# A change to a kernel

A Trainium2 kernel in Tile for eight cores. Each change is traced through the code before it is run; then its result is given, and at the end why.

## The reference

~~~python
import numpy as np
import jax
import jax.numpy as jnp
def _softmax(x, axis=-1):
    return jax.nn.softmax(x, axis=axis)
def _gelu(x):
    return jax.nn.gelu(x, approximate=True)
def _silu(x):
    return jax.nn.silu(x)
def _sigmoid(x):
    return jax.nn.sigmoid(x)
def _layernorm(x, axis=-1, eps=1e-05):
    m = jnp.mean(x, axis=axis, keepdims=True)
    v = jnp.var(x, axis=axis, keepdims=True)
    return (x - m) / jnp.sqrt(v + eps)
def _scatter_add(tgt, idx, src, axis=0):
    return tgt.at[idx].add(src)
def _segment_sum(src, seg, n):
    return jax.ops.segment_sum(src, seg, n)
kernel_name = 'mk_adj_ffn_d1_adj_r2_ceccd5'
def setup_float32(seed: int=0):
    np.random.seed(seed)
    _w = jnp.asarray
    def _rec_inputs():
        import jax
        import jax.numpy as jnp
        _gk = jax.random.key(0)
        x = -0.0002928 + 1 * jax.random.normal(jax.random.fold_in(_gk, 1), (16, 512, 128), jnp.float32)
        _a = jax.random.bernoulli(jax.random.fold_in(_gk, 2), 0.03125, (16, 512, 512))
        _a = jnp.logical_or(_a, jnp.swapaxes(_a, -1, -2))
        _a = jnp.logical_or(_a, jnp.eye(512, dtype=bool))
        _af = _a.astype(jnp.float32)
        _af = _af * jax.random.uniform(jax.random.fold_in(_gk, 3), (16, 512, 512), jnp.float32, 0.05, 1)
        adj = _af
        return (x, adj)
    x, adj = _rec_inputs()
    def _L0_gnn_setup():
        import jax, jax.numpy as jnp
        import numpy as np
        key = jax.random.key(0)
        k1, k2, k3, k4 = jax.random.split(key, 4)
        B, N, F_in, F_out = (8, 1024, 128, 128)
        x = jax.random.normal(k1, (B, N, F_in), dtype=jnp.float32)
        adj = jax.random.uniform(k2, (B, N, N), dtype=jnp.float32)
        stdv = 1.0 / np.sqrt(F_out)
        weight = jax.random.uniform(k3, (F_in, F_out), dtype=jnp.float32, minval=-stdv, maxval=stdv)
        bias = jax.random.uniform(k4, (F_out,), dtype=jnp.float32, minval=-stdv, maxval=stdv)
        return {'x': x, 'adj': adj, 'weight': weight, 'bias': bias}
    _L0_gnn_all = _L0_gnn_setup()
    _L0_gnn_in = {k: v for k, v in _L0_gnn_all.items() if k in ('weight', 'bias')}
    del _L0_gnn_all
    def _L0_ffn_setup():
        import jax, jax.numpy as jnp
        import numpy as np
        TOP_K = 2
        LN_EPS = 1e-05
        key = jax.random.key(0)
        ks = jax.random.split(key, 8)
        B, S, D, E, H = (16, 512, 128, 8, 512)
        x = jax.random.normal(ks[0], (B, S, D), dtype=jnp.float32)
        Wr = jax.random.normal(ks[1], (D, E), dtype=jnp.float32) * 0.1
        br = jnp.zeros((E,), dtype=jnp.float32)
        ln_g = jnp.ones((E, D), dtype=jnp.float32)
        ln_b = jnp.zeros((E, D), dtype=jnp.float32)
        W1 = jax.random.normal(ks[2], (E, D, H), dtype=jnp.float32) * (1.0 / np.sqrt(D))
        b1 = jnp.zeros((E, H), dtype=jnp.float32)
        W2 = jax.random.normal(ks[3], (E, H, D), dtype=jnp.float32) * (1.0 / np.sqrt(H))
        b2 = jnp.zeros((E, D), dtype=jnp.float32)
        return {'x': x, 'Wr': Wr, 'br': br, 'ln_g': ln_g, 'ln_b': ln_b, 'W1': W1, 'b1': b1, 'W2': W2, 'b2': b2}
    _L0_ffn_all = _L0_ffn_setup()
    _L0_ffn_in = {k: v for k, v in _L0_ffn_all.items() if k in ('Wr', 'br', 'ln_g', 'ln_b', 'W1', 'b1', 'W2', 'b2')}
    del _L0_ffn_all
    return {'x': x, 'adj': adj, 'L0_gnn_weight': _L0_gnn_in['weight'], 'L0_gnn_bias': _L0_gnn_in['bias'], 'L0_ffn_Wr': _L0_ffn_in['Wr'], 'L0_ffn_br': _L0_ffn_in['br'], 'L0_ffn_ln_g': _L0_ffn_in['ln_g'], 'L0_ffn_ln_b': _L0_ffn_in['ln_b'], 'L0_ffn_W1': _L0_ffn_in['W1'], 'L0_ffn_b1': _L0_ffn_in['b1'], 'L0_ffn_W2': _L0_ffn_in['W2'], 'L0_ffn_b2': _L0_ffn_in['b2']}
def reference_float32(x, adj, L0_gnn_weight, L0_gnn_bias, L0_ffn_Wr, L0_ffn_br, L0_ffn_ln_g, L0_ffn_ln_b, L0_ffn_W1, L0_ffn_b1, L0_ffn_W2, L0_ffn_b2):
    import jax
    import jax.numpy as jnp
    def _L0_gnn_ref(x, adj, weight, bias):
        import jax, jax.numpy as jnp
        import numpy as np
        support = jnp.einsum('bni,io->bno', x, weight)
        out = jnp.einsum('bnm,bmo->bno', adj, support)
        return out + bias
    def _L0_ffn_ref(x, Wr, br, ln_g, ln_b, W1, b1, W2, b2):
        import jax, jax.numpy as jnp
        import numpy as np
        TOP_K = 2
        LN_EPS = 1e-05
        B, S, D = x.shape
        N = B * S
        xt = x.reshape(N, D)
        logits = xt @ Wr + br
        probs = jax.nn.softmax(logits, axis=-1)
        top_p, top_idx = jax.lax.top_k(probs, TOP_K)
        weights = top_p / top_p.sum(axis=-1, keepdims=True)
        mu = xt.mean(axis=-1, keepdims=True)
        var = ((xt - mu) ** 2).mean(axis=-1, keepdims=True)
        xn = (xt - mu) * jax.lax.rsqrt(var + LN_EPS)
        xe = xn[None, :, :] * ln_g[:, None, :] + ln_b[:, None, :]
        h = jax.nn.gelu(jnp.einsum('end,edh->enh', xe, W1) + b1[:, None, :], approximate=False)
        y = jnp.einsum('enh,ehd->end', h, W2) + b2[:, None, :]
        y_tok = jnp.transpose(y, (1, 0, 2))
        sel = jnp.take_along_axis(y_tok, top_idx[:, :, None], axis=1)
        out = (weights[:, :, None] * sel).sum(axis=1)
        return out.reshape(B, S, D)
    x = x + _L0_gnn_ref(_layernorm(x, axis=-1), adj, L0_gnn_weight, L0_gnn_bias)
    x = x + _L0_ffn_ref(_layernorm(x, axis=-1), L0_ffn_Wr, L0_ffn_br, L0_ffn_ln_g, L0_ffn_ln_b, L0_ffn_W1, L0_ffn_b1, L0_ffn_W2, L0_ffn_b2)
    return x
_drawn_inputs = setup_float32
def setup_float32(seed=0):
    import zlib
    import numpy as np
    out = dict(_drawn_inputs(seed))
    spreads = {'L0_ffn_br': (0.0, 0.1),
     'L0_ffn_ln_g': (1.0, 0.2),
     'L0_ffn_ln_b': (0.0, 0.355),
     'L0_ffn_b1': (0.0, 0.357),
     'L0_ffn_b2': (0.0, 0.1)}
    factors = {}
    for name, (base, spread) in spreads.items():
        noise = np.random.default_rng([zlib.crc32(name.encode()), seed]).standard_normal(out[name].shape)
        drawn = base * np.exp(spread * noise) if base else spread * noise
        out[name] = jnp.asarray(drawn.astype(out[name].dtype))
    for name, factor in factors.items():
        out[name] = (out[name] * factor).astype(out[name].dtype)
    return out
def setup_inputs():
    return {k: jnp.asarray(v).astype(jnp.bfloat16) for k, v in setup_float32(0).items()}
def reference(**inputs):
    out = reference_float32(**{k: v.astype(jnp.float32) for k, v in inputs.items()})
    return jax.tree.map(lambda v: v.astype(jnp.bfloat16), out)
~~~

## The kernel

This version passes the check below.

~~~python
import numpy as np
import concourse.bass as bass
import concourse.tile as tile
from concourse import mybir
from concourse.replica_groups import get_cc_xor_peer_info
BF = mybir.dt.bfloat16
F32 = mybir.dt.float32
ALU = mybir.AluOpType
ACTF = mybir.ActivationFunctionType
AX = mybir.AxisListType
EPS = 1e-5
E, D, H, NT, NB = 8, 128, 512, 4, 2
def input_shard_spec():
    ax = ("core_a", "core_b", "hbm")
    return {"x": (ax, None, None), "adj": (ax, None, None)}
def bc(ap, dims):
    return bass.AP(tensor=ap.tensor, offset=ap.offset, ap=dims)
def kernel(tc, ins, outs):
    nc = tc.nc
    ins = {k: v[tuple(slice(None) for _ in v.shape)] for k, v in ins.items()}
    x, adj, out = ins["x"], ins["adj"], outs[0][:, :, :]
    ident_np = np.eye(128, dtype=np.float32)
    m_np = np.eye(128, dtype=np.float32)
    m_np[127, :] = -1.0
    m_np[:, 127] = 0.0
    ident_d = nc.inline_tensor(ident_np, name="ident_c")
    m_d = nc.inline_tensor(m_np, name="m_c")
    import contextlib
    with contextlib.ExitStack() as st:
        cp = st.enter_context(tc.sbuf_pool(name="cp", bufs=1))
        wk = st.enter_context(tc.sbuf_pool(name="wk", bufs=2))
        hp = st.enter_context(tc.sbuf_pool(name="hp", bufs=3))
        psA = st.enter_context(tc.psum_pool(name="psA", bufs=2))
        psH = st.enter_context(tc.psum_pool(name="psH", bufs=2))
        psY = st.enter_context(tc.psum_pool(name="psY", bufs=2))
        xA = cp.tile([128, NB, NT, D], BF, name="xA")
        adjT = [cp.tile([128, NT, 512], BF, name=f"adjT{b}") for b in range(NB)]
        xT = cp.tile([128, 1, NB * 512], BF, name="xT")
        WT = cp.tile([128, 1, D], BF, name="WT")
        xB = cp.tile([128, NB, NT, D], BF, name="xB")
        W = cp.tile([128, D], BF, name="W")
        Wr = cp.tile([128, E], BF, name="Wr")
        biasb = cp.tile([128, D], BF, name="biasb")
        biasc = cp.tile([128, 1], BF, name="biasc")
        brb = cp.tile([128, E], BF, name="brb")
        gT = cp.tile([128, E], BF, name="gT")
        bT = cp.tile([128, E], BF, name="bT")
        W1 = cp.tile([128, E, H], BF, name="W1")
        W2 = cp.tile([128, E, NT, D], BF, name="W2")
        b1p = cp.tile([128, E, H], BF, name="b1p")
        b2 = cp.tile([E, D], BF, name="b2")
        ident = cp.tile([128, 128], BF, name="ident")
        Mc = cp.tile([128, 128], BF, name="Mc")
        nc.sync.dma_start(out=xA[:, 0], in_=x[0].rearrange("(t p) d -> p t d", p=128))
        nc.scalar.dma_start(out=W[:], in_=ins["L0_gnn_weight"][:, :])
        nc.gpsimd.dma_start(out=ident[:], in_=ident_d[:])
        nc.gpsimd.dma_start(out=Mc[:], in_=m_d[:])
        nc.sync.dma_start_transpose(out=adjT[0][:], in_=adj[0])
        nc.sync.dma_start(out=xA[:, 1], in_=x[1].rearrange("(t p) d -> p t d", p=128))
        nc.sync.dma_start_transpose(out=WT[:], in_=ins["L0_gnn_weight"][:, :])
        nc.sync.dma_start_transpose(out=xT[:], in_=x.rearrange("b n d -> (b n) d"))
        nc.sync.dma_start_transpose(out=adjT[1][:], in_=adj[1])
        nc.scalar.dma_start(out=Wr[:], in_=ins["L0_ffn_Wr"][:, :])
        nc.scalar.dma_start(out=xB[:], in_=x.rearrange("b (p t) d -> p b t d", t=NT))
        bias = ins["L0_gnn_bias"]
        nc.gpsimd.dma_start(out=biasb[:], in_=bias[None, :].broadcast_to([128, D]))
        nc.gpsimd.dma_start(out=biasc[:], in_=bias[:, None])
        nc.gpsimd.dma_start(out=brb[:], in_=ins["L0_ffn_br"][None, :].broadcast_to([128, E]))
        with nc.allow_non_contiguous_dma("small transposed loads"):
            nc.gpsimd.dma_start(out=gT[:], in_=ins["L0_ffn_ln_g"].rearrange("e d -> d e"))
            nc.gpsimd.dma_start(out=bT[:], in_=ins["L0_ffn_ln_b"].rearrange("e d -> d e"))
        nc.gpsimd.dma_start(out=b2[:], in_=ins["L0_ffn_b2"][:, :])
        nc.scalar.dma_start(out=W1[:], in_=ins["L0_ffn_W1"].rearrange("e d h -> d e h"))
        nc.scalar.dma_start(out=W2[:], in_=ins["L0_ffn_W2"].rearrange("e (p c) d -> p e c d", c=NT))
        mhalf = cp.tile([128, NT], F32, name="mhalf")
        nc.gpsimd.memset(mhalf[:], -0.5)
        ones = cp.tile([128, 128], BF, name="ones")
        nc.gpsimd.memset(ones[:], 1.0)
        nc.gpsimd.memset(b1p[:], 0.0)
        nc.gpsimd.dma_start(out=b1p[127:128], in_=ins["L0_ffn_b1"][None, :, :])
        xn = [cp.tile([128, NT, D], BF, name=f"xn{b}") for b in range(NB)]
        for b in range(NB):
            nc.gpsimd.memset(xn[b][:, :, 127:128], 1.0)
        wwp = psA.tile([128, 32], F32, name="wwp", tag="pa")
        nc.tensor.matmul(wwp[:, 0:8], lhsT=WT[:, 0, :], rhs=Wr[:], start=True, stop=True)
        nc.tensor.matmul(wwp[:, 8:16], lhsT=ones[:], rhs=Wr[:], start=True, stop=True)
        nc.tensor.matmul(wwp[:, 16:24], lhsT=biasc[:, 0:1].broadcast_to([128, 128]), rhs=Wr[:], start=True, stop=True)
        wwh = cp.tile([128, E], BF, name="wwh")
        wwl = cp.tile([128, E], BF, name="wwl")
        cst = cp.tile([128, 16], F32, name="cst")
        nc.vector.tensor_copy(wwh[:], wwp[:, 0:8])
        nc.vector.tensor_tensor(wwl[:], wwp[:, 0:8], wwh[:], op=ALU.subtract)
        nc.vector.tensor_copy(cst[:], wwp[:, 8:24])
        W1f = cp.tile([128, E, NT, D], BF, name="W1f")
        L = cp.tile([128, E, 128], BF, name="L")
        def fold(e):
            nc.gpsimd.tensor_scalar(L[:, e, :], Mc[:], gT[:, e : e + 1], None, op0=ALU.mult)
            nc.gpsimd.tensor_copy(L[:, e, 127:128], bT[:, e : e + 1])
            ps = psY.tile([128, H], F32, name="fps", tag="py")
            nc.tensor.matmul(ps[:], lhsT=L[:, e, :], rhs=W1[:, e, :], start=True, stop=False)
            nc.tensor.matmul(ps[:], lhsT=ident[:], rhs=b1p[:, e, :], start=False, stop=True)
            nc.scalar.copy(W1f[:, e].rearrange("p c q -> p q c"), ps[:].rearrange("p (q c) -> p q c", c=NT))
        xb = cp.tile([128, NB, NT, D], F32, name="xb")
        nc.gpsimd.tensor_tensor(
            xb[:].rearrange("p b t d -> p (b t) d"), xB[:].rearrange("p b t d -> p (b t) d"),
            biasb[:].unsqueeze(1).broadcast_to([128, NB * NT, D]), op=ALU.add)
        def ln_stats(src_tiles):
            st_ = wk.tile([128, NT, 6], F32, name="bst")
            mv = wk.tile([128, NT, 2], F32, name="mv")
            for t in range(NT):
                nc.vector.bn_stats(st_[:, t], src_tiles(t))
            for t in range(NT):
                nc.vector.bn_aggr(mv[:, t], st_[:, t])
            r = wk.tile([128, NT], F32, name="r")
            ve = wk.tile([128, NT], F32, name="ve")
            nc.gpsimd.tensor_scalar(ve[:], mv[:, :, 1], EPS, None, op0=ALU.add)
            nc.gpsimd.tensor_tensor(r[:], ve[:], mhalf[:], op=ALU.pow)
            return mv, r
        x2 = [cp.tile([128, NT, D], F32, name=f"x2_{b}") for b in range(NB)]
        xnT = [cp.tile([128, 512], BF, name=f"xnT{b}") for b in range(NB)]
        G = [cp.tile([128, NT, E], F32, name=f"G{b}") for b in range(NB)]
        fin = [cp.tile([128, NT, D], BF, name=f"fin{b}") for b in range(NB)]
        acc = [cp.tile([128, NT, D], F32, name=f"acc{b}") for b in range(NB)]
        def phase_a(b):
            mv, r = ln_stats(lambda t: xA[:, b, t, :])
            xn0 = wk.tile([128, NT, D], BF, name="xn0")
            for t in range(NT):
                nc.vector.tensor_scalar(xn0[:, t], xA[:, b, t], mv[:, t, 0:1], r[:, t : t + 1],
                                        op0=ALU.subtract, op1=ALU.mult)
            zp = psA.tile([128, 512], F32, name="zp", tag="pa")
            for t in range(NT):
                nc.tensor.matmul(zp[:], lhsT=xn0[:, t], rhs=adjT[b][:, t, :], start=(t == 0), stop=(t == NT - 1))
            zT = wk.tile([128, 512], BF, name="zT")
            nc.vector.tensor_copy(zT[:], zp[:])
            zTv = zT[:].rearrange("p (q t) -> p t q", t=NT)
            xTv = xT[:, 0, b * 512 : (b + 1) * 512].rearrange("p (q t) -> p t q", t=NT)
            gp = psA.tile([128, NT, D], F32, name="gp", tag="pa")
            lg = psA.tile([128, NT, E], F32, name="lg", tag="pa")
            for t in range(NT):
                nc.tensor.matmul(gp[:, t], lhsT=zTv[:, t], rhs=W[:], start=True, stop=True)
            for t in range(NT):
                nc.tensor.matmul(lg[:, t], lhsT=zTv[:, t], rhs=wwh[:], start=True, stop=False)
                nc.tensor.matmul(lg[:, t], lhsT=zTv[:, t], rhs=wwl[:], start=False, stop=False)
                nc.tensor.matmul(lg[:, t], lhsT=xTv[:, t], rhs=Wr[:], start=False, stop=True)
            nc.vector.tensor_tensor(x2[b][:], gp[:], xb[:, b], op=ALU.add)
            mv2, r2 = ln_stats(lambda t: x2[b][:, t, :])
            u = wk.tile([128, NT], F32, name="u")
            nc.gpsimd.tensor_tensor(u[:], r2[:], r2[:], op=ALU.mult)
            nc.gpsimd.tensor_scalar(u[:], u[:], -EPS, 1.0 + EPS, op0=ALU.mult, op1=ALU.add)
            nc.gpsimd.tensor_tensor(u[:], u[:], mhalf[:], op=ALU.pow)
            nc.gpsimd.tensor_tensor(u[:], u[:], r2[:], op=ALU.mult)
            for t in range(NT):
                nc.vector.tensor_scalar(xn[b][:, t, 0:127], x2[b][:, t, 0:127], mv2[:, t, 0:1], u[:, t : t + 1],
                                        op0=ALU.subtract, op1=ALU.mult)
            rl = wk.tile([128, NT, E], F32, name="rl")
            t1 = wk.tile([128, NT, E], F32, name="t1")
            nc.vector.tensor_tensor(rl[:], lg[:], cst[:, 8:16].unsqueeze(1).broadcast_to([128, NT, E]), op=ALU.add)
            nc.vector.tensor_tensor(t1[:], cst[:, 0:8].unsqueeze(1).broadcast_to([128, NT, E]),
                                    mv2[:, :, 0:1].broadcast_to([128, NT, E]), op=ALU.mult)
            nc.vector.tensor_tensor(rl[:], rl[:], t1[:], op=ALU.subtract)
            nc.vector.tensor_tensor(rl[:], rl[:], r2[:].unsqueeze(2).broadcast_to([128, NT, E]), op=ALU.mult)
            nc.vector.tensor_tensor(rl[:], rl[:], brb[:].unsqueeze(1).broadcast_to([128, NT, E]), op=ALU.add)
            m8 = wk.tile([128, NT, 8], F32, name="m8")
            for t in range(NT):
                nc.vector.max(m8[:, t], rl[:, t])
            d12 = wk.tile([128, NT], F32, name="d12")
            nc.vector.tensor_tensor(d12[:], m8[:, :, 0], m8[:, :, 1], op=ALU.subtract)
            w12 = wk.tile([128, NT, 2], F32, name="w12")
            nc.scalar.activation(w12[:, :, 0], d12[:], ACTF.Tanh, scale=0.5)
            nc.scalar.activation(w12[:, :, 1], d12[:], ACTF.Tanh, scale=-0.5)
            nc.vector.tensor_scalar(w12[:], w12[:], 0.5, 0.5, op0=ALU.mult, op1=ALU.add)
            e1 = wk.tile([128, NT, E], F32, name="e1")
            e2 = wk.tile([128, NT, E], F32, name="e2")
            for k, ek in ((0, e1), (1, e2)):
                nc.vector.tensor_tensor(ek[:], rl[:], m8[:, :, k : k + 1].broadcast_to([128, NT, E]), op=ALU.is_equal)
                nc.vector.tensor_tensor(ek[:], ek[:], w12[:, :, k : k + 1].broadcast_to([128, NT, E]), op=ALU.mult)
            nc.vector.tensor_tensor(G[b][:], e1[:], e2[:], op=ALU.add)
            tp = psA.tile([128, 512], BF, name="tp", tag="pa")
            for t in range(NT):
                nc.tensor.transpose(tp[:, t * 128 : (t + 1) * 128], xn[b][:, t, :], ident[:])
            nc.vector.tensor_copy(xnT[b][:], tp[:])
            Gb = wk.tile([128, NT, E], BF, name="Gb")
            nc.gpsimd.tensor_copy(Gb[:], G[b][:])
            gtp = psA.tile([E, 512], BF, name="gtp", tag="pa")
            for t in range(NT):
                nc.tensor.transpose(gtp[:, t * 128 : (t + 1) * 128], Gb[:, t, :], ident[:])
            GT = wk.tile([E, 512], BF, name="GT")
            nc.vector.tensor_copy(GT[:], gtp[:])
            b2p = psA.tile([128, NT, D], F32, name="b2p", tag="pa")
            for t in range(NT):
                nc.tensor.matmul(b2p[:, t], lhsT=GT[:, t * 128 : (t + 1) * 128], rhs=b2[:], start=True, stop=True)
            nc.vector.tensor_tensor(acc[b][:], b2p[:], x2[b][:], op=ALU.add)
        def ffn(b, e):
            hs = []
            for hh in range(2):
                hps = psH.tile([128, 2, 512], F32, name="hps")
                for c in range(2):
                    nc.tensor.matmul(hps[:, c], lhsT=W1f[:, e, hh * 2 + c], rhs=xnT[b][:], start=True, stop=True)
                h = hp.tile([128, 2, 512], BF, name="h")
                nc.scalar.activation(h[:], hps[:], ACTF.Gelu)
                hs.append(h)
            yp = psY.tile([128, NT, D], F32, name="yp", tag="py")
            for t in range(NT):
                for c in range(NT):
                    nc.tensor.matmul(yp[:, t], lhsT=hs[c // 2][:, c % 2, t * 128 : (t + 1) * 128], rhs=W2[:, e, c],
                                     start=(c == 0), stop=(c == NT - 1))
            for t in range(NT):
                dst = fin[b] if e == E - 1 else acc[b]
                nc.vector.scalar_tensor_tensor(dst[:, t], yp[:, t], G[b][:, t, e : e + 1], acc[b][:, t],
                                               op0=ALU.mult, op1=ALU.add)
        recv = [cp.tile([128, 7, NT, D], BF, name=f"recv{b}") for b in range(NB)]
        for e in range(E):
            fold(e)
        phase_a(0)
        phase_a(1)
        for b in range(NB):
            for e in range(E):
                ffn(b, e)
        for b in range(NB):
            nc.gpsimd.memset(recv[b][:], 0.0)
        ov = out.rearrange("(r b) (p t) d -> b p r (t d)", b=NB, t=NT)
        with tc.collective(replica_groups=[list(range(8))], shared_outs=[r[:] for r in recv], sems=NB) as cc:
            for b in range(NB):
                for arm in tc.SwitchCoreId([mybir.EngineType.Pool], n=512):
                    rank = arm.logical % 8
                    if rank != 0:
                        peer = get_cc_xor_peer_info(arm.logical, rank, node_id_4=arm.node_id_4)
                        cc.remote_dma(recv[b][:, rank - 1], fin[b][:], remote_sem=cc.sems[b], pid=peer.peer_pid,
                                      routing_id=peer.peer_routing_id, dma_engine_mask=peer.peer_dma_mask)
                    else:
                        tot = 0
                        cc.wait_entry_barrier(synchronizes=[recv[b][:]])
                        for r in range(1, 8):
                            pr = get_cc_xor_peer_info(arm.logical, r, node_id_4=arm.node_id_4)
                            tot += bin(pr.peer_dma_mask).count("1")
                        cc.wait_inc(cc.sems[b], tot, acquire=[recv[b][:]])
                nc.sync.dma_start(out=ov[b][:, 0, :], in_=fin[b][:].rearrange("p t d -> p (t d)"))
                nc.sync.dma_start(out=ov[b][:, 1:8, :], in_=recv[b][:].rearrange("p r t d -> p r (t d)"))
~~~

## The check

Each version is built for the chip and then run in the instruction-level simulator with its race detector on. The run must end, and the outputs must be finite and agree with the reference within bounds. A version can fail by a data race, a semaphore race, a deadlock, NaN or inf, wrong values, a read of memory that it has not written, or a refusal by the build. The simulator fills memory that was never written with NaN and refuses most reads of bytes that still belong to an earlier tile. Tile gives a tile its slot at its first write; tiles of one tag take their slots in the order in which the code first writes them, while other ready work may be reordered; a deadlock over slots is found when the kernel is built. The race detector takes semaphore waits and drains, with what follows from them, as order. Queue order serves between TensorE's matmuls and transposes, except in the row-tile case below; on another engine it does not order a compute instruction's write after an earlier compute instruction's read, whatever the distance. It also counts as data races, when nothing orders them, two engines on one PSUM bank and 32-partition quadrant, reads included; two matmuls from different row tiles of one tiling mode into one bank and quadrant; and two Pool instructions in which different Q7 cores both read or both write the same 16 partitions, the cores being counted from each operand's start partition. A wait on an engine's compute instruction covers its earlier compute instructions. Most reads of SBUF or PSUM bytes last written under another tensor's name are refused, padding included.

## Change 1, to the kernel above

~~~diff
--- before.py
+++ after.py
@@ -1,3 +1,5 @@
+import contextlib
+import ml_dtypes
 import numpy as np
 import concourse.bass as bass
 import concourse.tile as tile
@@ -5,234 +7,327 @@
 from concourse.replica_groups import get_cc_xor_peer_info
 BF = mybir.dt.bfloat16
 F32 = mybir.dt.float32
+I32 = mybir.dt.int32
 ALU = mybir.AluOpType
 ACTF = mybir.ActivationFunctionType
-AX = mybir.AxisListType
+ENG = mybir.EngineType
 EPS = 1e-5
 E, D, H, NT, NB = 8, 128, 512, 4, 2
+MAGIC = 0x5F3759DF
 def input_shard_spec():
     ax = ("core_a", "core_b", "hbm")
     return {"x": (ax, None, None), "adj": (ax, None, None)}
-def bc(ap, dims):
-    return bass.AP(tensor=ap.tensor, offset=ap.offset, ap=dims)
 def kernel(tc, ins, outs):
     nc = tc.nc
     ins = {k: v[tuple(slice(None) for _ in v.shape)] for k, v in ins.items()}
     x, adj, out = ins["x"], ins["adj"], outs[0][:, :, :]
-    ident_np = np.eye(128, dtype=np.float32)
-    m_np = np.eye(128, dtype=np.float32)
-    m_np[127, :] = -1.0
-    m_np[:, 127] = 0.0
-    ident_d = nc.inline_tensor(ident_np, name="ident_c")
-    m_d = nc.inline_tensor(m_np, name="m_c")
-    import contextlib
+    c_np = np.zeros((128, 256), dtype=np.float32)
+    c_np[:, :128] = np.eye(128)
+    c_np[:, 128:] = np.eye(128)
+    c_np[127, 128:] = -1.0
+    c_np[:, 255] = 0.0
+    c_d = nc.inline_tensor(c_np.astype(ml_dtypes.bfloat16), name="const_c")
     with contextlib.ExitStack() as st:
         cp = st.enter_context(tc.sbuf_pool(name="cp", bufs=1))
         wk = st.enter_context(tc.sbuf_pool(name="wk", bufs=2))
         hp = st.enter_context(tc.sbuf_pool(name="hp", bufs=3))
-        psA = st.enter_context(tc.psum_pool(name="psA", bufs=2))
+        psX = st.enter_context(tc.psum_pool(name="psX", bufs=1))
+        psZ = st.enter_context(tc.psum_pool(name="psZ", bufs=1))
         psH = st.enter_context(tc.psum_pool(name="psH", bufs=2))
         psY = st.enter_context(tc.psum_pool(name="psY", bufs=2))
-        xA = cp.tile([128, NB, NT, D], BF, name="xA")
-        adjT = [cp.tile([128, NT, 512], BF, name=f"adjT{b}") for b in range(NB)]
-        xT = cp.tile([128, 1, NB * 512], BF, name="xT")
-        WT = cp.tile([128, 1, D], BF, name="WT")
-        xB = cp.tile([128, NB, NT, D], BF, name="xB")
-        W = cp.tile([128, D], BF, name="W")
-        Wr = cp.tile([128, E], BF, name="Wr")
-        biasb = cp.tile([128, D], BF, name="biasb")
-        biasc = cp.tile([128, 1], BF, name="biasc")
-        brb = cp.tile([128, E], BF, name="brb")
-        gT = cp.tile([128, E], BF, name="gT")
-        bT = cp.tile([128, E], BF, name="bT")
-        W1 = cp.tile([128, E, H], BF, name="W1")
-        W2 = cp.tile([128, E, NT, D], BF, name="W2")
-        b1p = cp.tile([128, E, H], BF, name="b1p")
-        b2 = cp.tile([E, D], BF, name="b2")
-        ident = cp.tile([128, 128], BF, name="ident")
-        Mc = cp.tile([128, 128], BF, name="Mc")
-        nc.sync.dma_start(out=xA[:, 0], in_=x[0].rearrange("(t p) d -> p t d", p=128))
+        def T(name, shape, dt=BF):
+            return cp.tile(shape, dt, name=name)
+        xA = [T(f"xA{b}", [128, NT, D]) for b in range(NB)]
+        adjT = [T(f"adjT{b}", [128, NT, 512]) for b in range(NB)]
+        xT = T("xT", [128, 1, NB * 512])
+        W, Wr, WT = T("W", [128, D]), T("Wr", [128, E]), T("WT", [128, D])
+        cst_c = T("cst_c", [128, 256])
+        ident, Mc = cst_c[:, 0:128], cst_c[:, 128:256]
+        pack, packT = T("pack", [128, 128]), T("packT", [128, 33])
+        selr = T("selr", [128, 128])
+        brb = T("brb", [128, E])
+        W1, W2 = T("W1", [128, E, H]), T("W2", [128, E, NT, D])
+        b1, b2 = T("b1", [E, H]), T("b2", [E, D])
+        sel = T("sel", [E, E, 128])
+        L, W1f = T("L", [128, E, 128]), T("W1f", [128, E, NT, D])
+        wwh, wwl, cst = T("wwh", [128, E]), T("wwl", [128, E]), T("cst", [128, 16], F32)
+        ones = T("ones", [128, 128])
+        xn0 = [T(f"xn0_{b}", [128, NT, D]) for b in range(NB)]
+        xn = [T(f"xn{b}", [128, NT, D]) for b in range(NB)]
+        zT = [T(f"zT{b}", [128, 512]) for b in range(NB)]
+        xnT = [T(f"xnT{b}", [128, 512]) for b in range(NB)]
+        G = [T(f"G{b}", [128, NT, E], F32) for b in range(NB)]
+        Gb = [T(f"Gb{b}", [128, NT, E]) for b in range(NB)]
+        GT = [T(f"GT{b}", [E, 512]) for b in range(NB)]
+        acc = [T(f"acc{b}", [128, NT, D], F32) for b in range(NB)]
+        pieces = [(0, 0, 4), (1, 0, 2), (1, 2, 2)]
+        fin = [T(f"fin{i}", [128, n, D]) for i, (b, t0, n) in enumerate(pieces)]
+        recv = [T(f"recv{i}", [128, 7, n, D]) for i, (b, t0, n) in enumerate(pieces)]
+        warm = T("warm", [128, 8], F32)
+        V, P, A, PE = nc.vector, nc.gpsimd, nc.scalar, nc.tensor
+        man = tc.manual_schedule(engines={ENG.PE, ENG.Activation, ENG.DVE, ENG.Pool, ENG.SP})
+        man.__enter__()
+        w1v = ins["L0_ffn_W1"].rearrange("e d h -> d e h")
+        w2v = ins["L0_ffn_W2"].rearrange("e (p c) d -> p e c d", c=NT)
+        nc.sync.dma_start(out=xA[0][:], in_=x[0].rearrange("(t p) d -> p t d", p=128))
+        nc.sync.dma_start_transpose(out=adjT[0][:], in_=adj[0])
+        nc.sync.dma_start_transpose(out=xT[:], in_=x.rearrange("b n d -> (b n) d"))
+        nc.sync.dma_start(out=W1[:, 0:2], in_=w1v[:, 0:2])
+        nc.sync.dma_start(out=xA[1][:], in_=x[1].rearrange("(t p) d -> p t d", p=128))
+        nc.sync.dma_start(out=W1[:, 2:4], in_=w1v[:, 2:4])
+        nc.sync.dma_start(out=W2[:, 0:2], in_=w2v[:, 0:2])
+        nc.sync.dma_start_transpose(out=adjT[1][:], in_=adj[1])
+        nc.sync.dma_start(out=W1[:, 4:6], in_=w1v[:, 4:6])
+        nc.sync.dma_start(out=W2[:, 2:4], in_=w2v[:, 2:4])
+        nc.sync.dma_start(out=W1[:, 6:8], in_=w1v[:, 6:8])
+        nc.sync.dma_start(out=W2[:, 4:8], in_=w2v[:, 4:8])
+        P.memset(pack[:], 0.0)
+        nc.scalar.dma_start(out=cst_c[:], in_=c_d[:])
         nc.scalar.dma_start(out=W[:], in_=ins["L0_gnn_weight"][:, :])
-        nc.gpsimd.dma_start(out=ident[:], in_=ident_d[:])
-        nc.gpsimd.dma_start(out=Mc[:], in_=m_d[:])
-        nc.sync.dma_start_transpose(out=adjT[0][:], in_=adj[0])
-        nc.sync.dma_start(out=xA[:, 1], in_=x[1].rearrange("(t p) d -> p t d", p=128))
-        nc.sync.dma_start_transpose(out=WT[:], in_=ins["L0_gnn_weight"][:, :])
-        nc.sync.dma_start_transpose(out=xT[:], in_=x.rearrange("b n d -> (b n) d"))
-        nc.sync.dma_start_transpose(out=adjT[1][:], in_=adj[1])
         nc.scalar.dma_start(out=Wr[:], in_=ins["L0_ffn_Wr"][:, :])
-        nc.scalar.dma_start(out=xB[:], in_=x.rearrange("b (p t) d -> p b t d", t=NT))
-        bias = ins["L0_gnn_bias"]
-        nc.gpsimd.dma_start(out=biasb[:], in_=bias[None, :].broadcast_to([128, D]))
-        nc.gpsimd.dma_start(out=biasc[:], in_=bias[:, None])
-        nc.gpsimd.dma_start(out=brb[:], in_=ins["L0_ffn_br"][None, :].broadcast_to([128, E]))
-        with nc.allow_non_contiguous_dma("small transposed loads"):
-            nc.gpsimd.dma_start(out=gT[:], in_=ins["L0_ffn_ln_g"].rearrange("e d -> d e"))
-            nc.gpsimd.dma_start(out=bT[:], in_=ins["L0_ffn_ln_b"].rearrange("e d -> d e"))
-        nc.gpsimd.dma_start(out=b2[:], in_=ins["L0_ffn_b2"][:, :])
-        nc.scalar.dma_start(out=W1[:], in_=ins["L0_ffn_W1"].rearrange("e d h -> d e h"))
-        nc.scalar.dma_start(out=W2[:], in_=ins["L0_ffn_W2"].rearrange("e (p c) d -> p e c d", c=NT))
-        mhalf = cp.tile([128, NT], F32, name="mhalf")
-        nc.gpsimd.memset(mhalf[:], -0.5)
-        ones = cp.tile([128, 128], BF, name="ones")
-        nc.gpsimd.memset(ones[:], 1.0)
-        nc.gpsimd.memset(b1p[:], 0.0)
-        nc.gpsimd.dma_start(out=b1p[127:128], in_=ins["L0_ffn_b1"][None, :, :])
-        xn = [cp.tile([128, NT, D], BF, name=f"xn{b}") for b in range(NB)]
+        P.dma_start(out=pack[0:8], in_=ins["L0_ffn_ln_g"][:, :])
+        P.dma_start(out=pack[8:16], in_=ins["L0_ffn_ln_b"][:, :])
+        P.dma_start(out=pack[32:33], in_=ins["L0_gnn_bias"][None, :])
+        P.dma_start(out=b1[:], in_=ins["L0_ffn_b1"][:, :])
+        P.dma_start(out=brb[:], in_=ins["L0_ffn_br"][None, :].broadcast_to([128, E]))
+        P.dma_start(out=b2[:], in_=ins["L0_ffn_b2"][:, :])
+        V.memset(warm[:], 0.0)
+        V.memset(selr[:], 0.0)
+        V.memset(selr[32:33], 1.0)
+        V.memset(ones[:], 1.0)
+        V.memset(sel[:], 0.0)
         for b in range(NB):
-            nc.gpsimd.memset(xn[b][:, :, 127:128], 1.0)
-        wwp = psA.tile([128, 32], F32, name="wwp", tag="pa")
-        nc.tensor.matmul(wwp[:, 0:8], lhsT=WT[:, 0, :], rhs=Wr[:], start=True, stop=True)
-        nc.tensor.matmul(wwp[:, 8:16], lhsT=ones[:], rhs=Wr[:], start=True, stop=True)
-        nc.tensor.matmul(wwp[:, 16:24], lhsT=biasc[:, 0:1].broadcast_to([128, 128]), rhs=Wr[:], start=True, stop=True)
-        wwh = cp.tile([128, E], BF, name="wwh")
-        wwl = cp.tile([128, E], BF, name="wwl")
-        cst = cp.tile([128, 16], F32, name="cst")
-        nc.vector.tensor_copy(wwh[:], wwp[:, 0:8])
-        nc.vector.tensor_tensor(wwl[:], wwp[:, 0:8], wwh[:], op=ALU.subtract)
-        nc.vector.tensor_copy(cst[:], wwp[:, 8:24])
-        W1f = cp.tile([128, E, NT, D], BF, name="W1f")
-        L = cp.tile([128, E, 128], BF, name="L")
-        def fold(e):
-            nc.gpsimd.tensor_scalar(L[:, e, :], Mc[:], gT[:, e : e + 1], None, op0=ALU.mult)
-            nc.gpsimd.tensor_copy(L[:, e, 127:128], bT[:, e : e + 1])
-            ps = psY.tile([128, H], F32, name="fps", tag="py")
-            nc.tensor.matmul(ps[:], lhsT=L[:, e, :], rhs=W1[:, e, :], start=True, stop=False)
-            nc.tensor.matmul(ps[:], lhsT=ident[:], rhs=b1p[:, e, :], start=False, stop=True)
-            nc.scalar.copy(W1f[:, e].rearrange("p c q -> p q c"), ps[:].rearrange("p (q c) -> p q c", c=NT))
-        xb = cp.tile([128, NB, NT, D], F32, name="xb")
-        nc.gpsimd.tensor_tensor(
-            xb[:].rearrange("p b t d -> p (b t) d"), xB[:].rearrange("p b t d -> p (b t) d"),
-            biasb[:].unsqueeze(1).broadcast_to([128, NB * NT, D]), op=ALU.add)
-        def ln_stats(src_tiles):
-            st_ = wk.tile([128, NT, 6], F32, name="bst")
-            mv = wk.tile([128, NT, 2], F32, name="mv")
-            for t in range(NT):
-                nc.vector.bn_stats(st_[:, t], src_tiles(t))
-            for t in range(NT):
-                nc.vector.bn_aggr(mv[:, t], st_[:, t])
-            r = wk.tile([128, NT], F32, name="r")
-            ve = wk.tile([128, NT], F32, name="ve")
-            nc.gpsimd.tensor_scalar(ve[:], mv[:, :, 1], EPS, None, op0=ALU.add)
-            nc.gpsimd.tensor_tensor(r[:], ve[:], mhalf[:], op=ALU.pow)
-            return mv, r
-        x2 = [cp.tile([128, NT, D], F32, name=f"x2_{b}") for b in range(NB)]
-        xnT = [cp.tile([128, 512], BF, name=f"xnT{b}") for b in range(NB)]
-        G = [cp.tile([128, NT, E], F32, name=f"G{b}") for b in range(NB)]
-        fin = [cp.tile([128, NT, D], BF, name=f"fin{b}") for b in range(NB)]
-        acc = [cp.tile([128, NT, D], F32, name=f"acc{b}") for b in range(NB)]
-        def phase_a(b):
-            mv, r = ln_stats(lambda t: xA[:, b, t, :])
-            xn0 = wk.tile([128, NT, D], BF, name="xn0")
-            for t in range(NT):
-                nc.vector.tensor_scalar(xn0[:, t], xA[:, b, t], mv[:, t, 0:1], r[:, t : t + 1],
-                                        op0=ALU.subtract, op1=ALU.mult)
-            zp = psA.tile([128, 512], F32, name="zp", tag="pa")
-            for t in range(NT):
-                nc.tensor.matmul(zp[:], lhsT=xn0[:, t], rhs=adjT[b][:, t, :], start=(t == 0), stop=(t == NT - 1))
-            zT = wk.tile([128, 512], BF, name="zT")
-            nc.vector.tensor_copy(zT[:], zp[:])
-            zTv = zT[:].rearrange("p (q t) -> p t q", t=NT)
+            V.memset(xn[b][:, :, 127:128], 1.0)
+        A.activation(warm[:], warm[:], ACTF.Gelu)
+        def bn(mv, src):
+            s6 = wk.tile([128, NT, 6], F32, name="s6")
+            for t in range(NT):
+                V.bn_stats(s6[:, t], src(t))
+                V.bn_aggr(mv[:, t], s6[:, t])
+        def newton(y, vv, n):
+            nh = wk.tile([128, 8], F32, name="nh")
+            ib = wk.tile([128, 8], I32, name="ib")
+            s = wk.tile([128, 8], F32, name="ns")
+            V.tensor_scalar(ib[:, :n], vv[:, :n].bitcast(I32), 1, None, op0=ALU.logical_shift_right)
+            V.tensor_scalar(y[:, :n].bitcast(I32), ib[:, :n], -1, MAGIC, op0=ALU.mult, op1=ALU.add)
+            V.tensor_scalar(nh[:, :n], vv[:, :n], -0.5, None, op0=ALU.mult)
+            for _ in range(2):
+                V.tensor_tensor(s[:, :n], y[:, :n], nh[:, :n], op=ALU.mult)
+                V.tensor_tensor(s[:, :n], s[:, :n], y[:, :n], op=ALU.mult)
+                V.scalar_tensor_tensor(y[:, :n], s[:, :n], 1.5, y[:, :n], op0=ALU.add, op1=ALU.mult)
+        mv1 = [T(f"mv1_{b}", [128, NT, 2], F32) for b in range(NB)]
+        mv2 = [T(f"mv2_{b}", [128, NT, 2], F32) for b in range(NB)]
+        y1 = [T(f"y1_{b}", [128, 8], F32) for b in range(NB)]
+        y2 = [T(f"y2_{b}", [128, 8], F32) for b in range(NB)]
+        def ln1_newton(b):
+            vv = wk.tile([128, 8], F32, name="vv")
+            V.tensor_scalar(vv[:, 0:4], mv1[b][:, :, 1], EPS, None, op0=ALU.add)
+            newton(y1[b], vv, 4)
+        def ln1_apply(b, eng, ts=range(NT)):
+            for t in ts:
+                eng.tensor_scalar(xn0[b][:, t], xA[b][:, t], mv1[b][:, t, 0:1], y1[b][:, t : t + 1],
+                                  op0=ALU.subtract, op1=ALU.mult)
+        def zmm(b):
+            zp = psZ.tile([128, 512], F32, name="zp", tag="pz")
+            for t in range(NT):
+                PE.matmul(zp[:], lhsT=xn0[b][:, t], rhs=adjT[b][:, t, :], start=(t == 0), stop=(t == NT - 1))
+            return zp
+        def gnn(b):
+            zTv = zT[b][:].rearrange("p (q t) -> p t q", t=NT)
             xTv = xT[:, 0, b * 512 : (b + 1) * 512].rearrange("p (q t) -> p t q", t=NT)
-            gp = psA.tile([128, NT, D], F32, name="gp", tag="pa")
-            lg = psA.tile([128, NT, E], F32, name="lg", tag="pa")
-            for t in range(NT):
-                nc.tensor.matmul(gp[:, t], lhsT=zTv[:, t], rhs=W[:], start=True, stop=True)
-            for t in range(NT):
-                nc.tensor.matmul(lg[:, t], lhsT=zTv[:, t], rhs=wwh[:], start=True, stop=False)
-                nc.tensor.matmul(lg[:, t], lhsT=zTv[:, t], rhs=wwl[:], start=False, stop=False)
-                nc.tensor.matmul(lg[:, t], lhsT=xTv[:, t], rhs=Wr[:], start=False, stop=True)
-            nc.vector.tensor_tensor(x2[b][:], gp[:], xb[:, b], op=ALU.add)
-            mv2, r2 = ln_stats(lambda t: x2[b][:, t, :])
-            u = wk.tile([128, NT], F32, name="u")
-            nc.gpsimd.tensor_tensor(u[:], r2[:], r2[:], op=ALU.mult)
-            nc.gpsimd.tensor_scalar(u[:], u[:], -EPS, 1.0 + EPS, op0=ALU.mult, op1=ALU.add)
-            nc.gpsimd.tensor_tensor(u[:], u[:], mhalf[:], op=ALU.pow)
-            nc.gpsimd.tensor_tensor(u[:], u[:], r2[:], op=ALU.mult)
-            for t in range(NT):
-                nc.vector.tensor_scalar(xn[b][:, t, 0:127], x2[b][:, t, 0:127], mv2[:, t, 0:1], u[:, t : t + 1],
-                                        op0=ALU.subtract, op1=ALU.mult)
+            gp = psX.tile([128, NT, D], F32, name="gp")
+            lg = psZ.tile([128, NT, E], F32, name="lg", tag="pz")
+            for t in range(NT):
+                PE.matmul(gp[:, t], lhsT=selr[:], rhs=pack[:], start=True, stop=False)
+                PE.matmul(gp[:, t], lhsT=xTv[:, t], rhs=ident, start=False, stop=False)
+                PE.matmul(gp[:, t], lhsT=zTv[:, t], rhs=W[:], start=False, stop=True)
+            for t in range(NT):
+                PE.matmul(lg[:, t], lhsT=zTv[:, t], rhs=wwh[:], start=True, stop=False)
+                PE.matmul(lg[:, t], lhsT=zTv[:, t], rhs=wwl[:], start=False, stop=False)
+                PE.matmul(lg[:, t], lhsT=xTv[:, t], rhs=Wr[:], start=False, stop=True)
+            return gp, lg
+        def ln2_newton(b):
+            vv = wk.tile([128, 8], F32, name="vv")
+            V.tensor_scalar(vv[:, 0:4], mv2[b][:, :, 1], EPS, None, op0=ALU.add)
+            V.tensor_scalar(vv[:, 4:8], mv2[b][:, :, 1], 1.0 + EPS, EPS * EPS, op0=ALU.mult, op1=ALU.add)
+            newton(y2[b], vv, 8)
+        def ln2_apply(b, gp):
+            for t in range(NT):
+                V.tensor_scalar(xn[b][:, t, 0:127], gp[:, t, 0:127], mv2[b][:, t, 0:1], y2[b][:, 4 + t : 5 + t],
+                                op0=ALU.subtract, op1=ALU.mult)
+        def xn_transpose(b):
+            tp = psZ.tile([128, 512], BF, name="tp", tag="pz")
+            for t in range(NT):
+                PE.transpose(tp[:, t * 128 : (t + 1) * 128], xn[b][:, t, :], ident)
+            V.tensor_copy(xnT[b][:], tp[:])
+        def logits(b, lg):
             rl = wk.tile([128, NT, E], F32, name="rl")
+            V.tensor_tensor(rl[:], lg[:], cst[:, 8:16].unsqueeze(1).broadcast_to([128, NT, E]), op=ALU.add)
+            return rl
+        def routing(b, rl, eng):
             t1 = wk.tile([128, NT, E], F32, name="t1")
-            nc.vector.tensor_tensor(rl[:], lg[:], cst[:, 8:16].unsqueeze(1).broadcast_to([128, NT, E]), op=ALU.add)
-            nc.vector.tensor_tensor(t1[:], cst[:, 0:8].unsqueeze(1).broadcast_to([128, NT, E]),
-                                    mv2[:, :, 0:1].broadcast_to([128, NT, E]), op=ALU.mult)
-            nc.vector.tensor_tensor(rl[:], rl[:], t1[:], op=ALU.subtract)
-            nc.vector.tensor_tensor(rl[:], rl[:], r2[:].unsqueeze(2).broadcast_to([128, NT, E]), op=ALU.mult)
-            nc.vector.tensor_tensor(rl[:], rl[:], brb[:].unsqueeze(1).broadcast_to([128, NT, E]), op=ALU.add)
+            eng.tensor_tensor(t1[:], cst[:, 0:8].unsqueeze(1).broadcast_to([128, NT, E]),
+                              mv2[b][:, :, 0:1].broadcast_to([128, NT, E]), op=ALU.mult)
+            eng.tensor_tensor(rl[:], rl[:], t1[:], op=ALU.subtract)
+            eng.tensor_tensor(rl[:], rl[:], y2[b][:, 0:4].unsqueeze(2).broadcast_to([128, NT, E]), op=ALU.mult)
+            eng.tensor_tensor(rl[:], rl[:], brb[:].unsqueeze(1).broadcast_to([128, NT, E]), op=ALU.add)
             m8 = wk.tile([128, NT, 8], F32, name="m8")
             for t in range(NT):
-                nc.vector.max(m8[:, t], rl[:, t])
+                V.max(m8[:, t], rl[:, t])
             d12 = wk.tile([128, NT], F32, name="d12")
-            nc.vector.tensor_tensor(d12[:], m8[:, :, 0], m8[:, :, 1], op=ALU.subtract)
+            eng.tensor_tensor(d12[:], m8[:, :, 0], m8[:, :, 1], op=ALU.subtract)
             w12 = wk.tile([128, NT, 2], F32, name="w12")
-            nc.scalar.activation(w12[:, :, 0], d12[:], ACTF.Tanh, scale=0.5)
-            nc.scalar.activation(w12[:, :, 1], d12[:], ACTF.Tanh, scale=-0.5)
-            nc.vector.tensor_scalar(w12[:], w12[:], 0.5, 0.5, op0=ALU.mult, op1=ALU.add)
+            A.activation(w12[:, :, 0], d12[:], ACTF.Tanh, scale=0.5)
+            A.activation(w12[:, :, 1], d12[:], ACTF.Tanh, scale=-0.5)
             e1 = wk.tile([128, NT, E], F32, name="e1")
             e2 = wk.tile([128, NT, E], F32, name="e2")
             for k, ek in ((0, e1), (1, e2)):
-                nc.vector.tensor_tensor(ek[:], rl[:], m8[:, :, k : k + 1].broadcast_to([128, NT, E]), op=ALU.is_equal)
-                nc.vector.tensor_tensor(ek[:], ek[:], w12[:, :, k : k + 1].broadcast_to([128, NT, E]), op=ALU.mult)
-            nc.vector.tensor_tensor(G[b][:], e1[:], e2[:], op=ALU.add)
-            tp = psA.tile([128, 512], BF, name="tp", tag="pa")
-            for t in range(NT):
-                nc.tensor.transpose(tp[:, t * 128 : (t + 1) * 128], xn[b][:, t, :], ident[:])
-            nc.vector.tensor_copy(xnT[b][:], tp[:])
-            Gb = wk.tile([128, NT, E], BF, name="Gb")
-            nc.gpsimd.tensor_copy(Gb[:], G[b][:])
-            gtp = psA.tile([E, 512], BF, name="gtp", tag="pa")
-            for t in range(NT):
-                nc.tensor.transpose(gtp[:, t * 128 : (t + 1) * 128], Gb[:, t, :], ident[:])
-            GT = wk.tile([E, 512], BF, name="GT")
-            nc.vector.tensor_copy(GT[:], gtp[:])
-            b2p = psA.tile([128, NT, D], F32, name="b2p", tag="pa")
-            for t in range(NT):
-                nc.tensor.matmul(b2p[:, t], lhsT=GT[:, t * 128 : (t + 1) * 128], rhs=b2[:], start=True, stop=True)
-            nc.vector.tensor_tensor(acc[b][:], b2p[:], x2[b][:], op=ALU.add)
-        def ffn(b, e):
-            hs = []
-            for hh in range(2):
-                hps = psH.tile([128, 2, 512], F32, name="hps")
-                for c in range(2):
-                    nc.tensor.matmul(hps[:, c], lhsT=W1f[:, e, hh * 2 + c], rhs=xnT[b][:], start=True, stop=True)
-                h = hp.tile([128, 2, 512], BF, name="h")
-                nc.scalar.activation(h[:], hps[:], ACTF.Gelu)
-                hs.append(h)
-            yp = psY.tile([128, NT, D], F32, name="yp", tag="py")
-            for t in range(NT):
+                V.tensor_tensor(ek[:], rl[:], m8[:, :, k : k + 1].broadcast_to([128, NT, E]), op=ALU.is_equal)
+            eng.tensor_scalar(w12[:], w12[:], 0.5, 0.5, op0=ALU.mult, op1=ALU.add)
+            for k, ek in ((0, e1), (1, e2)):
+                eng.tensor_tensor(ek[:], ek[:], w12[:, :, k : k + 1].broadcast_to([128, NT, E]), op=ALU.mult)
+            eng.tensor_tensor(G[b][:], e1[:], e2[:], op=ALU.add)
+            eng.tensor_copy(Gb[b][:], G[b][:])
+        def gate_T(b):
+            gtp = psZ.tile([E, 512], BF, name="gtp", tag="pz")
+            for t in range(NT):
+                PE.transpose(gtp[:, t * 128 : (t + 1) * 128], Gb[b][:, t, :], ident)
+            V.tensor_copy(GT[b][:], gtp[:])
+        def b2_acc(b, gp):
+            for t in range(NT):
+                PE.matmul(gp[:, t], lhsT=GT[b][:, t * 128 : (t + 1) * 128], rhs=b2[:], start=False, stop=True,
+                          skip_group_check=True)
+            A.copy(acc[b][:], gp[:])
+        def fold(e):
+            ps = psY.tile([128, H], F32, name="fps", tag="py")
+            PE.matmul(ps[:], lhsT=L[:, e, :], rhs=W1[:, e, :], start=True, stop=False)
+            PE.matmul(ps[:], lhsT=sel[:, e, :], rhs=b1[:], start=False, stop=True)
+            A.copy(W1f[:, e].rearrange("p c q -> p q c"), ps[:].rearrange("p (q c) -> p q c", c=NT))
+        hs = {}
+        def Hs(b, e, g):
+            hps = psH.tile([128, NT, 256], F32, name="hps")
+            for c in range(NT):
+                PE.matmul(hps[:, c], lhsT=W1f[:, e, c], rhs=xnT[b][:, g * 256 : (g + 1) * 256], start=True, stop=True)
+            h = hp.tile([128, NT, 256], BF, name="h")
+            A.activation(h[:], hps[:], ACTF.Gelu)
+            hs[b, e, g] = h
+        def Ys(b, e, g):
+            h = hs.pop((b, e, g))
+            yp = psY.tile([128, 2, D], F32, name="yp", tag="py")
+            for t in range(2):
                 for c in range(NT):
-                    nc.tensor.matmul(yp[:, t], lhsT=hs[c // 2][:, c % 2, t * 128 : (t + 1) * 128], rhs=W2[:, e, c],
-                                     start=(c == 0), stop=(c == NT - 1))
-            for t in range(NT):
-                dst = fin[b] if e == E - 1 else acc[b]
-                nc.vector.scalar_tensor_tensor(dst[:, t], yp[:, t], G[b][:, t, e : e + 1], acc[b][:, t],
-                                               op0=ALU.mult, op1=ALU.add)
-        recv = [cp.tile([128, 7, NT, D], BF, name=f"recv{b}") for b in range(NB)]
-        for e in range(E):
+                    PE.matmul(yp[:, t], lhsT=h[:, c, t * 128 : (t + 1) * 128], rhs=W2[:, e, c],
+                              start=(c == 0), stop=(c == NT - 1))
+            return yp
+        def comb(b, e, g, yp):
+            for t in range(2):
+                tt = 2 * g + t
+                if e == E - 1:
+                    dst = fin[0][:, tt] if b == 0 else fin[1 + g][:, t]
+                else:
+                    dst = acc[b][:, tt]
+                V.scalar_tensor_tensor(dst, yp[:, t], G[b][:, tt, e : e + 1], acc[b][:, tt], op0=ALU.mult, op1=ALU.add)
+        bn(mv1[0], lambda t: xA[0][:, t])
+        ln1_newton(0)
+        ln1_apply(0, V)
+        pkT = psY.tile([128, 128], BF, name="pkT", tag="py")
+        PE.transpose(pkT[:], pack[:], ident)
+        A.copy(packT[:], pkT[:, 0:33])
+        wtp = psY.tile([128, 128], BF, name="wtp", tag="py")
+        PE.transpose(wtp[:], W[:], ident)
+        A.copy(WT[:], wtp[:])
+        for e in range(0, E, 2):
+            P.tensor_tensor(L[:, e : e + 2], Mc.unsqueeze(1).broadcast_to([128, 2, 128]),
+                            packT[:, e : e + 2].unsqueeze(2).broadcast_to([128, 2, 128]), op=ALU.mult)
+            P.tensor_copy(L[:, e : e + 2, 127], packT[:, 8 + e : 10 + e])
+            if e == 0:
+                P.tensor_copy(sel[:, :, 127], ident[0:8, 0:8])
+        wwp = psY.tile([128, 32], F32, name="wwp", tag="py")
+        PE.matmul(wwp[:, 0:8], lhsT=WT[:], rhs=Wr[:], start=True, stop=True)
+        PE.matmul(wwp[:, 8:16], lhsT=ones[:], rhs=Wr[:], start=True, stop=True)
+        PE.matmul(wwp[:, 16:24], lhsT=packT[:, 32:33].broadcast_to([128, 128]), rhs=Wr[:], start=True, stop=True)
+        V.tensor_copy(wwh[:], wwp[:, 0:8])
+        V.tensor_tensor(wwl[:], wwp[:, 0:8], wwh[:], op=ALU.subtract)
+        V.tensor_copy(cst[:], wwp[:, 8:24])
+        zp = zmm(0)
+        V.tensor_copy(zT[0][:, 0:256], zp[:, 0:256])
+        A.copy(zT[0][:, 256:512], zp[:, 256:512])
+        gp, lg = gnn(0)
+        bn(mv2[0], lambda t: gp[:, t])
+        rl = logits(0, lg)
+        ln2_newton(0)
+        ln2_apply(0, gp)
+        for e in range(3):
             fold(e)
-        phase_a(0)
-        phase_a(1)
-        for b in range(NB):
-            for e in range(E):
-                ffn(b, e)
-        for b in range(NB):
-            nc.gpsimd.memset(recv[b][:], 0.0)
-        ov = out.rearrange("(r b) (p t) d -> b p r (t d)", b=NB, t=NT)
-        with tc.collective(replica_groups=[list(range(8))], shared_outs=[r[:] for r in recv], sems=NB) as cc:
-            for b in range(NB):
-                for arm in tc.SwitchCoreId([mybir.EngineType.Pool], n=512):
+        xn_transpose(0)
+        for i in range(3):
+            P.memset(recv[i][:].bitcast(F32), 0.0)
+        routing(0, rl, V)
+        steps = [(0, e, g) for e in range(E) for g in range(2)] + [(1, e, g) for g in range(2) for e in range(E)]
+        st1 = {}
+        def weave(i):
+            if i == 0:
+                gate_T(0)
+                b2_acc(0, gp)
+            if i == 1:
+                fold(3)
+                bn(mv1[1], lambda t: xA[1][:, t])
+            if i == 2:
+                ln1_newton(1)
+                ln1_apply(1, P)
+            if i == 3:
+                fold(4)
+            if i == 4:
+                zp1 = zmm(1)
+                A.copy(zT[1][:], zp1[:])
+                fold(5)
+            if i == 5:
+                st1["gp"], st1["lg"] = gnn(1)
+            if i == 6:
+                st1["rl"] = logits(1, st1["lg"])
+                bn(mv2[1], lambda t: st1["gp"][:, t])
+                fold(6)
+            if i == 7:
+                ln2_newton(1)
+            if i == 8:
+                ln2_apply(1, st1["gp"])
+                fold(7)
+            if i == 9:
+                xn_transpose(1)
+                routing(1, st1["rl"], P)
+            if i == 12:
+                gate_T(1)
+                b2_acc(1, st1["gp"])
+        n = len(steps)
+        Hs(*steps[0])
+        for i in range(n):
+            if i + 1 < n:
+                Hs(*steps[i + 1])
+            if i == 0:
+                yp = Ys(*steps[i])
+                weave(i)
+                comb(*steps[i], yp)
+            else:
+                weave(i)
+                yp = Ys(*steps[i])
+                comb(*steps[i], yp)
+        man.__exit__(None, None, None)
+        ov = out.rearrange("(r b) (p t) d -> b p r t d", b=NB, t=NT)
+        with tc.collective(replica_groups=[list(range(8))], shared_outs=[r[:] for r in recv], sems=3) as cc:
+            for i, (b, t0, nt) in enumerate(pieces):
+                for arm in tc.SwitchCoreId([ENG.Pool], n=512):
                     rank = arm.logical % 8
                     if rank != 0:
                         peer = get_cc_xor_peer_info(arm.logical, rank, node_id_4=arm.node_id_4)
-                        cc.remote_dma(recv[b][:, rank - 1], fin[b][:], remote_sem=cc.sems[b], pid=peer.peer_pid,
+                        cc.remote_dma(recv[i][:, rank - 1], fin[i][:], remote_sem=cc.sems[i], pid=peer.peer_pid,
                                       routing_id=peer.peer_routing_id, dma_engine_mask=peer.peer_dma_mask)
                     else:
                         tot = 0
-                        cc.wait_entry_barrier(synchronizes=[recv[b][:]])
+                        cc.wait_entry_barrier(synchronizes=[recv[i][:]])
                         for r in range(1, 8):
                             pr = get_cc_xor_peer_info(arm.logical, r, node_id_4=arm.node_id_4)
                             tot += bin(pr.peer_dma_mask).count("1")
-                        cc.wait_inc(cc.sems[b], tot, acquire=[recv[b][:]])
-                nc.sync.dma_start(out=ov[b][:, 0, :], in_=fin[b][:].rearrange("p t d -> p (t d)"))
-                nc.sync.dma_start(out=ov[b][:, 1:8, :], in_=recv[b][:].rearrange("p r t d -> p r (t d)"))
+                        cc.wait_inc(cc.sems[i], tot, acquire=[recv[i][:]])
+                nc.sync.dma_start(out=ov[b][:, 0, t0 : t0 + nt, :], in_=fin[i][:])
+                nc.sync.dma_start(out=ov[b][:, 1:8, t0 : t0 + nt, :].rearrange("p r t d -> p r (t d)"),
+                                  in_=recv[i][:].rearrange("p r t d -> p r (t d)"))
~~~

### Trace

1. The diff in order.
 - Constants become one bf16 inline tensor, loaded into the tile `cst_c`, with `ident` and `Mc` as slices of it.
 - Pools: psA (2 buffers) is replaced by psX (1) and psZ (1, tag `pz`). psH and psY keep 2 each.
 - Per-batch tiles `xA`, `xn0`, `zT`, `mv1`, `mv2`, `y1`, `y2` move to cp. `fin` and `recv` come in three pieces.
 - `tc.manual_schedule` covers five engines.
 - g, b and the bias arrive through `pack` and are transposed into `packT`. WT is made on PE.
 - `pow` becomes `newton` on Vector.
 - `gnn` adds bias and x inside `gp` by matmul. `b2_acc` later adds b2 into the same `gp` with `start=False`.
 - `fold` uses `sel` and `b1`. The FFN is split into `Hs`, `Ys` and `comb` over 256 columns, with other work woven in.
 - The collective uses three semaphores and three pieces.

2. PSUM space. `gp` is 4*128*4 = 2048 bytes, one bank. The `pz` tag takes one bank. `hps` is 4*256*4 = 4096 bytes, two banks, times 2 buffers = 4. `py` takes 2. The total is 8 of 8, so it fits. In `hps`, each c occupies 1024 bytes, so no matmul crosses a bank.

3. Does the single `pz` slot deadlock under the written order? Its tiles are zp0, lg0, tp0, gtp0, zp1, lg1, tp1, gtp1. zp0 is read by the two zT copies before `gnn(0)` writes lg0. lg0 is read by `logits(0)` before tp0. tp0 is copied before gtp0 in weave 0. gtp0 is copied in weave 0, and zp1 comes in weave 4. lg1 is written in weave 5 and read in weave 6, before tp1 in weave 9. gtp1 comes in weave 12. Every release is traced before the next first write. For psX, gp0 is last read by `A.copy(acc[b][:], gp[:])` in weave 0, and gp1 is first written in weave 5.

4. Slots of `py`, `hps` and `h`. At i=0, Ys(0) takes a `py` slot before weave 0, which takes none, and comb follows. At i=1, fold(3) takes one, freed by its own `A.copy`, then Ys(1) takes one. At i=31 there is only Ys. With `h`, at most h(i) and h(i+1) are live against 3 buffers. Activation order at i=1 is Gelu of step 2, then the fold copy; PE issued both producers in that order. No cycle appears.

5. Are weights ready in traced order? Folds 0 to 2 precede the loop. Expert 3 first appears at step 6, issued at i=5, after fold(3) at i=1. Expert 7 is step 14, issued at i=13, after fold(7) at i=8. Batch 1 starts at step 16, issued at i=15, after `xn_transpose(1)` at i=9, and acc[1] is written at i=12. All writes precede their reads.

6. Unwritten bytes? `pack` is zeroed whole, then rows 0-15 and 32 are loaded. `pkT[:, 0:33]` is written by the transpose. `sel` is zeroed, then column 127 is written from `ident[0:8, 0:8]`. Column 127 of xn is memset and the remaining 127 columns come from `ln2_apply`. `newton` uses only `:n`, and for n=8 both halves of vv are written. No gap is found.

7. Is the arithmetic of `newton` right? The seed is MAGIC minus v>>1. The Trainium skill says Vector arithmetic is fp32, exact only below 2^24, so the seed rounds by about 128 in the integer pattern, harmless to two Newton steps. s = -0.5*v*y*y, then (s+1.5)*y, the right step. For the second norm, 1/sqrt(var*(1+eps)+eps^2) is the product of both normalisations. This agrees with the reference.

8. Engines and banks. Pool operands are all SBUF: `packT`, `Mc`, `xA`, `rl`, `cst`. Vector and Activation each copy half of zp0 from one bank; Tile orders same-bank pairs of two engines. Vector instructions with PSUM take one tensor input from it. This holds for `scalar_tensor_tensor`, where only `yp` is in PSUM.

9. Now `gp` as an accumulator. In `gnn`, for t = 0..3:
 `PE.matmul(gp[:, t], lhsT=selr[:], rhs=pack[:], start=True, stop=False)`, then two with `start=False`. Afterwards `b2_acc` runs
 `PE.matmul(gp[:, t], lhsT=GT[b]..., rhs=b2[:], start=False, stop=True, skip_group_check=True)`.
 Question: are the written-bits of columns 0-511 still set when `b2_acc` comes? The Trainium skill's PSUM page states that a matmul with `first_mm` clears the bits, not the data, over the entire 2 KiB bank on the quadrants it writes. All four quadrants are written here, and `gp` is exactly one bank.

10. Bits by hand.
 - t=0: the start clears the bank and sets columns 0-127. Two adds follow, giving correct data.
 - t=1: the start clears the bank, columns 0-127 included, and sets 128-255.
 - t=2: the start clears again and sets 256-383.
 - t=3: the start clears again and sets 384-511.
 At the end only columns 384-511 carry the bit. Data in all four slices is intact, so `bn` and `ln2_apply` read correct x2; every group closed before the next start.

11. Does anything set the bits of t=0..2 before `b2_acc`? Between them, PE writes `lg`, `fps`, `tp`, `hps`, `yp` and `gtp`, all in other banks. Vector only reads `gp`, and the skill says Vector and Scalar accesses do not change the bits. So they stay clear.

12. `b2_acc`, t=0: bit clear, so the product GT.T @ b2 overwrites x2 in columns 0-127. The same happens for t=1 and t=2. For t=3 the bit is set, so it adds. Then `A.copy(acc[b][:], gp[:])` stores acc without x2 for t = 0, 1, 2. The earlier version read `b2p` and added `x2[b]` on Vector, so it did not depend on bits. The flag `skip_group_check` concerns only a check and restores no bit. Both batches take the same path. For three tokens in four the residual, x plus the GNN output, is missing from the result. x alone has unit spread, so the error is of the order of the output.

13. Remaining places. The collective indexes `recv[i]`, `fin[i]` and `cc.sems[i]` consistently for 3 pieces. `comb` writes `fin[0]` for b=0 and `fin[1+g]` for b=1, matching t0 = 0 and 2. One wait per semaphore takes the summed masks. No earlier stop is found there.

14. Weighing. No cycle, unordered access or unwritten read was found; the values stay finite. The overwrite in step 12 is certain on every schedule, since PE order is fixed. The forecast is wrong values, with the remaining doubt lying in how the simulator applies the bank-wide clear.

Verdict before the run: it gives wrong values (chance of passing: 14 in 100).

### Result

The version gave wrong values.

~~~text
AssertionError: relative error 8.361835e-01 > 2e-2
assert 0.8361834588555249 < 0.02
~~~

## Trying a fix

Steps 10 to 12 found it: later starts in `gnn` clear the bits of slices 0 to 2, so `b2_acc` loses x2 there; 8.361835e-01 against 2e-2 fits. `b2_acc` must form the whole sum inside one group per slice, which needs no bits left from `gnn`.

~~~diff
--- before.py
+++ after.py
@@ -195,7 +195,11 @@
             V.tensor_copy(GT[b][:], gtp[:])
         def b2_acc(b, gp):
-            for t in range(NT):
-                PE.matmul(gp[:, t], lhsT=GT[b][:, t * 128 : (t + 1) * 128], rhs=b2[:], start=False, stop=True,
-                          skip_group_check=True)
+            zTv = zT[b][:].rearrange("p (q t) -> p t q", t=NT)
+            xTv = xT[:, 0, b * 512 : (b + 1) * 512].rearrange("p (q t) -> p t q", t=NT)
+            for t in range(NT):
+                PE.matmul(gp[:, t], lhsT=selr[:], rhs=pack[:], start=True, stop=False)
+                PE.matmul(gp[:, t], lhsT=xTv[:, t], rhs=ident, start=False, stop=False)
+                PE.matmul(gp[:, t], lhsT=zTv[:, t], rhs=W[:], start=False, stop=False)
+                PE.matmul(gp[:, t], lhsT=GT[b][:, t * 128 : (t + 1) * 128], rhs=b2[:], start=False, stop=True)
             A.copy(acc[b][:], gp[:])
         def fold(e):
~~~

Each slice opens, receives bias, x, GNN term and b2, and closes before the next start; a later clear touches only bits of finished slices. The group check is active again. The patch adds 12 matmuls per batch, no tile and no PSUM bank. `zT[b]`, `xT` and `pack` keep their contents until then, and the rewrite waits for the earlier reads of `gp`. The remaining risk is a second value fault that the large error hid. Chance of passing: 90 in 100.

The patched version passed the check.

The pass confirms that rebuilding the whole sum in one group per slice removes the wrong values; the patched version was not run on a chip. It cures the fault: no product relies on bits from an earlier group, and `skip_group_check=True` is gone. It gives up adding b2 to the sum kept in `gp`, forming that sum twice. The same clears stay in `gnn`, where nothing accumulates across them now.

## Why change 1 failed

The rule is the Trainium skill's PSUM page: a starting matmul clears the bits, not the data, of the whole bank on the quadrants it writes, and a matmul without a start adds only where the bit is set. It is measured on trn2, so a chip would give the same wrong sums without an error (not run).

Before the change, each slice of `gp` was finished within its own group, `b2p` was a separate tile whose matmuls each had a start, and Vector added `x2[b]` from SBUF.

The trace in hindsight. The forecast was right, by the real cause, and steps 9 to 12 decided it. One detail of step 1 is false: `xA` does not move to cp, since it was a cp tile before and is only split per batch. Nothing later rests on it.

The doubt left in step 14 was how the simulator applies the clear. The pass agrees with the bank-wide reading: `gnn` is untouched, and only the matmuls into `gp` in `b2_acc` differ, which no longer need the bits that `gnn` leaves. Because the patched version leaves the slots, `newton`, `pack`, `sel` and the collective as they were, the trace's closings on them stand for the check.

To carry over. When a change adds a late `start=False` matmul into a bank whose slices were each opened by their own `start=True`, list which columns still hold written-bits after the last start; intact data does not mean that the next matmul adds.
